# Re-timing of pipeline stages inside the attention steps, and routing indices read one tile further ahead

A Trainium2 kernel in raw Bass, reviewed for correctness before it was run.

## The reference

~~~python
import numpy as np
import jax
import jax.numpy as jnp
def _softmax(x, axis=-1):
    return jax.nn.softmax(x, axis=axis)
def _gelu(x):
    return jax.nn.gelu(x, approximate=True)
def _silu(x):
    return jax.nn.silu(x)
def _sigmoid(x):
    return jax.nn.sigmoid(x)
def _layernorm(x, axis=-1, eps=1e-05):
    m = jnp.mean(x, axis=axis, keepdims=True)
    v = jnp.var(x, axis=axis, keepdims=True)
    return (x - m) / jnp.sqrt(v + eps)
def _scatter_add(tgt, idx, src, axis=0):
    return tgt.at[idx].add(src)
def _segment_sum(src, seg, n):
    return jax.ops.segment_sum(src, seg, n)
kernel_name = 'mk_decoder_postln_d1_seqx_r4_080300'
def setup_inputs(seed: int=0):
    np.random.seed(seed)
    _w = jnp.asarray
    def _rec_inputs():
        import jax
        import jax.numpy as jnp
        _rk = jax.random.key(seed)
        x = -0.0002928 + 1 * jax.random.normal(jax.random.fold_in(_rk, 1), (2, 1024, 256), jnp.float32)
        _lenS = 1024 - jax.random.randint(jax.random.fold_in(_rk, 7), (2,), 0, max(1, 1024 // 4) + 1, jnp.int32)
        _lenS2 = 77 - jax.random.randint(jax.random.fold_in(_rk, 8), (2,), 0, max(1, 77 // 4) + 1, jnp.int32)
        _ctx_1024P = jax.random.normal(jax.random.fold_in(_rk, 11), (2, 16, 256), jnp.float32)
        _ctx_1024c = jax.random.dirichlet(jax.random.fold_in(_rk, 511), 0.3 * jnp.ones((16,), jnp.float32), (2, 77))
        _ctx_1024t = jnp.einsum('bsk,bkd->bsd', _ctx_1024c, _ctx_1024P)
        _ctx_1024t = _ctx_1024t * jax.lax.rsqrt(jnp.mean(jnp.square(_ctx_1024t)) + 1e-12) * 0.953939
        ctx_1024 = -1.39393e-06 + 0.999914 * (_ctx_1024t + 0.3 * jax.random.normal(jax.random.fold_in(_rk, 611), (2, 77, 256), jnp.float32))
        _validS = jnp.arange(1024)[None, :] < _lenS[:, None]
        _validS2 = jnp.arange(77)[None, :] < _lenS2[:, None]
        _causal = jnp.tril(jnp.ones((1024, 1024), dtype=bool))
        mask_1x1xSxS2_bk1 = jnp.broadcast_to(_validS2[0:1, None, None, :], (1, 1, 1024, 77))
        return (x, ctx_1024, mask_1x1xSxS2_bk1)
    x, ctx_1024, mask_1x1xSxS2_bk1 = _rec_inputs()
    def _L0_attn_setup():
        import jax, jax.numpy as jnp
        import numpy as np
        D = 256
        B = 4
        S = 1024
        LN_EPS = 1e-05
        def _layer_norm(x, gamma, beta):
            mu = jnp.mean(x, axis=-1, keepdims=True)
            var = jnp.mean(jnp.square(x - mu), axis=-1, keepdims=True)
            return (x - mu) * jax.lax.rsqrt(var + LN_EPS) * gamma + beta
        key = jax.random.key(seed)
        ks = jax.random.split(key, 5)
        scale = 1.0 / np.sqrt(D)
        return {'hidden_states': jax.random.normal(ks[0], (B, S, D), dtype=jnp.float32), 'attention_mask': jnp.ones((B, S), dtype=jnp.int32), 'Wk': jax.random.normal(ks[1], (D, D), dtype=jnp.float32) * scale, 'bk': jnp.zeros((D,), dtype=jnp.float32), 'Wka': jax.random.normal(ks[2], (D, D), dtype=jnp.float32) * scale, 'bka': jnp.zeros((D,), dtype=jnp.float32), 'Wv': jax.random.normal(ks[3], (D, D), dtype=jnp.float32) * scale, 'bv': jnp.zeros((D,), dtype=jnp.float32), 'gamma': jnp.ones((D,), dtype=jnp.float32), 'beta': jnp.zeros((D,), dtype=jnp.float32)}
    _L0_attn_all = _L0_attn_setup()
    _L0_attn_in = {k: v for k, v in _L0_attn_all.items() if k in ('attention_mask', 'Wk', 'bk', 'Wka', 'bka', 'Wv', 'bv', 'gamma', 'beta')}
    del _L0_attn_all
    def _L0_xattn_setup():
        import jax, jax.numpy as jnp
        import numpy as np
        D_MODEL = 256
        NUM_HEADS = 16
        D_K = D_MODEL // NUM_HEADS
        def _split(x):
            B, S, _ = x.shape
            return x.reshape(B, S, NUM_HEADS, D_K).transpose(0, 2, 1, 3)
        key = jax.random.key(seed)
        ks = jax.random.split(key, 8)
        B, S = (2, 512)
        query = jax.random.normal(ks[0], (B, S, D_MODEL), dtype=jnp.float32)
        k_in = jax.random.normal(ks[1], (B, S, D_MODEL), dtype=jnp.float32)
        value = jax.random.normal(ks[2], (B, S, D_MODEL), dtype=jnp.float32)
        mask = jnp.triu(jnp.ones((S, S), dtype=bool), k=1)[None, None, :, :]
        scale = 1.0 / np.sqrt(D_MODEL)
        W_q = jax.random.normal(ks[3], (D_MODEL, D_MODEL), dtype=jnp.float32) * scale
        W_k = jax.random.normal(ks[4], (D_MODEL, D_MODEL), dtype=jnp.float32) * scale
        W_v = jax.random.normal(ks[5], (D_MODEL, D_MODEL), dtype=jnp.float32) * scale
        W_o = jax.random.normal(ks[6], (D_MODEL, D_MODEL), dtype=jnp.float32) * scale
        return {'query': query, 'key': k_in, 'value': value, 'mask': mask, 'W_q': W_q, 'W_k': W_k, 'W_v': W_v, 'W_o': W_o}
    _L0_xattn_all = _L0_xattn_setup()
    _L0_xattn_in = {k: v for k, v in _L0_xattn_all.items() if k in ('W_q', 'W_k', 'W_v', 'W_o')}
    del _L0_xattn_all
    def _L0_ffn_setup():
        import jax, jax.numpy as jnp
        import numpy as np
        B, S, H = (8, 256, 256)
        FF = 1024
        E = 8
        TOP_K = 2
        LN_EPS = 1e-12
        def _layernorm(x, w, b):
            mu = jnp.mean(x, axis=-1, keepdims=True)
            var = jnp.mean(jnp.square(x - mu), axis=-1, keepdims=True)
            return (x - mu) * jax.lax.rsqrt(var + LN_EPS) * w + b
        key = jax.random.key(seed)
        ks = jax.random.split(key, 8)
        sc_h = 1.0 / np.sqrt(H)
        sc_ff = 1.0 / np.sqrt(FF)
        return {'hidden_states': jax.random.normal(ks[0], (B, S, H), jnp.float32), 'router_w': jax.random.normal(ks[1], (E, H), jnp.float32) * sc_h, 'router_b': jnp.zeros((E,), jnp.float32), 'w1': jax.random.normal(ks[2], (E, FF, H), jnp.float32) * sc_h, 'b1': jax.random.normal(ks[3], (E, FF), jnp.float32) * 0.01, 'w2': jax.random.normal(ks[4], (E, H, FF), jnp.float32) * sc_ff, 'b2': jax.random.normal(ks[5], (E, H), jnp.float32) * 0.01, 'ln_w': jnp.ones((H,), jnp.float32), 'ln_b': jnp.zeros((H,), jnp.float32)}
    _L0_ffn_all = _L0_ffn_setup()
    _L0_ffn_in = {k: v for k, v in _L0_ffn_all.items() if k in ('router_w', 'router_b', 'w1', 'b1', 'w2', 'b2', 'ln_w', 'ln_b')}
    del _L0_ffn_all
    return {'x': x, 'ctx_1024': ctx_1024, 'mask_1x1xSxS2_bk1': mask_1x1xSxS2_bk1, 'L0_attn_attention_mask': _L0_attn_in['attention_mask'], 'L0_attn_Wk': _L0_attn_in['Wk'], 'L0_attn_bk': _L0_attn_in['bk'], 'L0_attn_Wka': _L0_attn_in['Wka'], 'L0_attn_bka': _L0_attn_in['bka'], 'L0_attn_Wv': _L0_attn_in['Wv'], 'L0_attn_bv': _L0_attn_in['bv'], 'L0_attn_gamma': _L0_attn_in['gamma'], 'L0_attn_beta': _L0_attn_in['beta'], 'L0_xattn_W_q': _L0_xattn_in['W_q'], 'L0_xattn_W_k': _L0_xattn_in['W_k'], 'L0_xattn_W_v': _L0_xattn_in['W_v'], 'L0_xattn_W_o': _L0_xattn_in['W_o'], 'L0_ffn_router_w': _L0_ffn_in['router_w'], 'L0_ffn_router_b': _L0_ffn_in['router_b'], 'L0_ffn_w1': _L0_ffn_in['w1'], 'L0_ffn_b1': _L0_ffn_in['b1'], 'L0_ffn_w2': _L0_ffn_in['w2'], 'L0_ffn_b2': _L0_ffn_in['b2'], 'L0_ffn_ln_w': _L0_ffn_in['ln_w'], 'L0_ffn_ln_b': _L0_ffn_in['ln_b']}
def reference(x, ctx_1024, mask_1x1xSxS2_bk1, L0_attn_attention_mask, L0_attn_Wk, L0_attn_bk, L0_attn_Wka, L0_attn_bka, L0_attn_Wv, L0_attn_bv, L0_attn_gamma, L0_attn_beta, L0_xattn_W_q, L0_xattn_W_k, L0_xattn_W_v, L0_xattn_W_o, L0_ffn_router_w, L0_ffn_router_b, L0_ffn_w1, L0_ffn_b1, L0_ffn_w2, L0_ffn_b2, L0_ffn_ln_w, L0_ffn_ln_b):
    import jax
    import jax.numpy as jnp
    def _L0_attn_ref(hidden_states, attention_mask, Wk, bk, Wka, bka, Wv, bv, gamma, beta):
        import jax, jax.numpy as jnp
        import numpy as np
        D = 256
        B = 4
        S = 1024
        LN_EPS = 1e-05
        def _layer_norm(x, gamma, beta):
            mu = jnp.mean(x, axis=-1, keepdims=True)
            var = jnp.mean(jnp.square(x - mu), axis=-1, keepdims=True)
            return (x - mu) * jax.lax.rsqrt(var + LN_EPS) * gamma + beta
        h = _layer_norm(hidden_states, gamma, beta)
        d_model = h.shape[-1]
        keys = jnp.einsum('bsd,ed->bse', h, Wk) + bk
        values = jnp.einsum('bsd,ed->bse', h, Wv) + bv
        key_att = jnp.einsum('bsd,ed->bse', keys, Wka) + bka
        keys_weight = jnp.exp(key_att / jnp.sqrt(jnp.asarray(d_model, h.dtype)))
        keys_weight = keys_weight / jnp.cumsum(keys_weight, axis=1)
        pooled_keys = jnp.cumsum(keys_weight * keys, axis=1)
        return pooled_keys * values
    def _L0_xattn_ref(query, key, value, mask, W_q, W_k, W_v, W_o):
        import jax, jax.numpy as jnp
        import numpy as np
        D_MODEL = 256
        NUM_HEADS = 16
        D_K = D_MODEL // NUM_HEADS
        def _split(x):
            B, S, _ = x.shape
            return x.reshape(B, S, NUM_HEADS, D_K).transpose(0, 2, 1, 3)
        Q = _split(query @ W_q.T)
        K = _split(key @ W_k.T)
        V = _split(value @ W_v.T)
        scores = jnp.einsum('bhqd,bhkd->bhqk', Q, K) / jnp.sqrt(jnp.float32(D_K))
        scores = jnp.where(mask, -jnp.inf, scores)
        attn_w = jax.nn.softmax(scores, axis=-1)
        attn_w = jnp.nan_to_num(attn_w, nan=0.0)
        out = jnp.einsum('bhqk,bhkd->bhqd', attn_w, V)
        B, _, Sq, _ = out.shape
        merged = out.transpose(0, 2, 1, 3).reshape(B, Sq, D_MODEL)
        return merged @ W_o.T
    def _L0_ffn_ref(hidden_states, router_w, router_b, w1, b1, w2, b2, ln_w, ln_b):
        import jax, jax.numpy as jnp
        import numpy as np
        B, S, H = (8, 256, 256)
        FF = 1024
        E = 8
        TOP_K = 2
        LN_EPS = 1e-12
        def _layernorm(x, w, b):
            mu = jnp.mean(x, axis=-1, keepdims=True)
            var = jnp.mean(jnp.square(x - mu), axis=-1, keepdims=True)
            return (x - mu) * jax.lax.rsqrt(var + LN_EPS) * w + b
        b, s, h = hidden_states.shape
        flat = hidden_states.reshape(-1, h)
        logits = flat @ router_w.T + router_b
        topk_vals, topk_idx = jax.lax.top_k(logits, TOP_K)
        topk_w = jax.nn.softmax(topk_vals, axis=-1)
        out = jnp.zeros_like(flat)
        n_exp = w1.shape[0]
        for e in range(n_exp):
            cw = jnp.sum(jnp.where(topk_idx == e, topk_w, 0.0), axis=-1)
            y = jax.nn.gelu(flat @ w1[e].T + b1[e], approximate=False)
            y = y @ w2[e].T + b2[e]
            out = out + y * cw[:, None]
        out = out.reshape(b, s, h) + hidden_states
        return _layernorm(out, ln_w, ln_b)
    x = _layernorm(x + _L0_attn_ref(x, L0_attn_attention_mask, L0_attn_Wk, L0_attn_bk, L0_attn_Wka, L0_attn_bka, L0_attn_Wv, L0_attn_bv, L0_attn_gamma, L0_attn_beta), axis=-1)
    x = _layernorm(x + _L0_xattn_ref(x, ctx_1024, ctx_1024, mask_1x1xSxS2_bk1, L0_xattn_W_q, L0_xattn_W_k, L0_xattn_W_v, L0_xattn_W_o), axis=-1)
    x = _layernorm(x + _L0_ffn_ref(x, L0_ffn_router_w, L0_ffn_router_b, L0_ffn_w1, L0_ffn_b1, L0_ffn_w2, L0_ffn_b2, L0_ffn_ln_w, L0_ffn_ln_b), axis=-1)
    return x
_drawn_inputs = setup_inputs
def setup_inputs(seed=0):
    import zlib
    import numpy as np
    out = dict(_drawn_inputs(seed))
    spreads = {'L0_attn_bk': (0.0, 0.1),
     'L0_attn_bka': (0.0, 2.0),
     'L0_attn_bv': (0.0, 0.1),
     'L0_attn_gamma': (1.0, 0.2),
     'L0_attn_beta': (0.0, 0.1),
     'L0_ffn_router_b': (0.0, 0.1),
     'L0_ffn_ln_w': (1.0, 0.2),
     'L0_ffn_ln_b': (0.0, 0.1)}
    factors = {'L0_ffn_b1': 23.703, 'L0_ffn_b2': 8.0}
    for name, (base, spread) in spreads.items():
        noise = np.random.default_rng([zlib.crc32(name.encode()), seed]).standard_normal(out[name].shape)
        drawn = base * np.exp(spread * noise) if base else spread * noise
        out[name] = jnp.asarray(drawn.astype(out[name].dtype))
    for name, factor in factors.items():
        out[name] = (out[name] * factor).astype(out[name].dtype)
    return out
~~~

## The kernel before

This version passed the check below.

Parts that the change does not touch are left out, as marked.

~~~python
from contextlib import ExitStack
import math
import concourse.bass as bass
from concourse import mybir
F32 = mybir.dt.float32
BF16 = mybir.dt.bfloat16
F16 = mybir.dt.float16
I32 = mybir.dt.int32
U32 = mybir.dt.uint32
U8 = mybir.dt.uint8
ALU = mybir.AluOpType
ACT = mybir.ActivationFunctionType
AX = mybir.AxisListType
P = 128
B, S, D = 2, 1024, 256
T = B * S
KD = D // P
TILES = T // P
CT = 4
CHUNK = CT * P
CPB = S // CHUNK
CHUNKS = T // CHUNK
SC = 77
HEADS, DK = 16, 16
HC = P // DK
HG = 4
VW = DK + 1
HALF = HEADS // 2
BLOCKS = -(-HALF * SC // P)
WIDE = BLOCKS * P
BLOCK_HEADS = tuple(tuple(h for h in range(HALF) if h * SC < (b + 1) * P and (h + 1) * SC > b * P) for b in range(BLOCKS))
UNITS = 2 * CT
RING_U = 3
E, FF = 8, 1024
KF = FF // P
TOPK = 2
SLOT_TILES = TOPK * T // P + E - 1
FIRST = 7
REST = SLOT_TILES - FIRST
LAST_TILE = SLOT_TILES - 1
XS_TILES = REST + 1
PER_E = T // P
COLS = (E - 1) * PER_E + SLOT_TILES + 9
YW_COLS = E * PER_E
EXT = 3
ROW = D + E * EXT
NOWHERE = 4096
SETS = ((0, FIRST), (FIRST, TILES - FIRST))
LAST = len(SETS) - 1
LATER = 32768.0
RANKS_AT = 384
LOGITS_AT = 320
SET_PAIRS = tuple(TOPK * n for _, n in SETS)
MARK_STEPS = 3
TWO = 2
EPS = 1e-5
EPS_FFN = 1e-12
MASKED = -1e30
QUADS = HEADS // 4
STEPS = CT * QUADS
GROUPS = TILES // CT
CONSTS_STEP = 10
RANKS_STEP = (CHUNKS - 1) * STEPS + 2
W1_ROW = KD * FF + KF
RING3 = 3
ROWS = 8
AHEAD = 5
BIASES = 4
IDX = 6
PIECES = ((0, 0, 1), (0, 1, 2), (0, 2, 4)) + tuple((n, j, j + 2) for n in range(1, CHUNKS) for j in (0, 2))
NP = len(PIECES)
LAST_PIECE = tuple(max(p for p in range(NP) if PIECES[p][0] == n) for n in range(CHUNKS))
ENDS_BATCH = tuple(p == LAST_PIECE[n] and n % CPB == CPB - 1 for p, (n, _, _) in enumerate(PIECES))
RPARTS = tuple(min(j1 - j0, KD) for _, j0, j1 in PIECES)
AHEAD_OF_SCORES = {"moments": 23, "normalise": 21, "turn": 17, "keys": 16, "key_weights": 15, "sum": 12, "invert0": 11,
                   "invert1": 10, "values": 10, "pool": 9, "times": 8, "attention": 9, "add": 8, "x1": 7, "x1_turn": 6, "queries": 5}
LATE_OF_LAST = ("add", "x1", "x1_turn", "queries")
FIRST_STEPS = {
    2: {"invert0": 0, "invert1": 1, "pool": 2, "times": 2, "attention": 2, "add": 3, "x1": 4, "x1_turn": 4, "queries": 5},
    3: {"turn": 1, "keys": 2, "key_weights": 3, "sum": 5, "invert0": 6, "invert1": 7, "values": 5, "pool": 8, "times": 9, "attention": 9, "add": 10, "x1": 10, "x1_turn": 11,
        "queries": 12},
    4: {"turn": 8, "keys": 9, "key_weights": 10, "sum": 12, "invert0": 14, "invert1": 15, "values": 13, "pool": 16, "times": 16,
        "attention": 16, "add": 17, "x1": 18, "x1_turn": 19, "queries": 20},
    5: {"moments": 13, "normalise": 14, "turn": 15, "keys": 16, "key_weights": 17, "sum": 20, "invert0": 20, "invert1": 21, "values": 21,
        "pool": 22, "times": 23, "attention": 23, "add": 25, "x1": 26, "x1_turn": 27, "queries": 28}}
def step_of(stage, p):
    if p < 2:
        return None
    if p in FIRST_STEPS:
        return FIRST_STEPS[p].get(stage)
    late = 1 if p == NP - 1 and stage in LATE_OF_LAST else 0
    return (p - 1) * 2 * QUADS - 2 - AHEAD_OF_SCORES[stage] + late
def piece_at(stage, H):
    for p in range(NP):
        if step_of(stage, p) == H:
            return p
    return None
BY_ACT = 3
SUMS_BEFORE_RESIDUAL = step_of("add", 5)
def logits_step(t):
    return min(t * QUADS + STEPS, CHUNKS * STEPS - 1)
def decoder_layer(nc, x, ctxT, maskT, wk, bk, wka, bka, wv, bv, gamma, beta, wq, wxk, wxv, wo,
                  rw, rb, w1b, w2, b2, lnw, lnb, out):
    rows_dram = nc.dram_tensor("token_rows", [1 + T, ROW], F32).ap()
    yw_dram = nc.dram_tensor("weighed_outputs", [1 + COLS * P, D], F32).ap()
    def tiles(rows):
        return rows.rearrange("(t p) d -> p t d", p=P)
    x_rows = tiles(x)
    x2_rows = tiles(rows_dram[1:1 + T, 0:D])
    ext_rows = tiles(rows_dram[1:1 + T, D:ROW])
    yw_cols = yw_dram[1:1 + COLS * P, :].rearrange("(a p) d -> a p d", p=P)
    with ExitStack() as ctx:
        def sb(name, shape, dt=F32):
            return ctx.enter_context(nc.sbuf_tensor(name, shape, dt))
        def sem(name):
            return ctx.enter_context(nc.semaphore(name))
        FRONT = sb("front_then_w1_ring", [P, 12 * 1024])
        W2 = sb("expert_w2", [P, E * KF * D])
        LATE = sb("front_weights_then_tail", [P, 8792])
        SECOND = sb("second_buffers", [P, 3 * 1024])
        R = sb("work", [P, 5888])
        w2_v = W2[:, :].rearrange("p (e k n) -> p e k n", e=E, k=KF)
        def slot(n):
            return FRONT[:, n * 1024:(n + 1) * 1024]
        def by_tile(ap):
            return ap.rearrange("p (j d) -> p j d", j=CT)
        def by_chunk(ap):
            return ap.rearrange("p (k n) -> p k n", k=KD)
        def second(n):
            return SECOND[:, n * 1024:(n + 1) * 1024]
        xc = [by_tile(slot(0)), by_tile(second(0))]
        x1 = [by_tile(slot(10)), by_tile(second(1))]
        qT = [by_chunk(slot(8)), by_chunk(second(2))]
        r2 = slot(11)[:, 0:2 * D].rearrange("p (j d) -> p j d", j=2)
        x2c = slot(11)[:, 2 * D:4 * D].rearrange("p (j d) -> p j d", j=2)
        def tiles_of(p):
# ... lines 137 to 163 left out
        def x1_of(p):
            n, j0, j1 = PIECES[p]
            return x1[n % 2][:, j0:j1]
        def q_of(p):
            n, j0, j1 = PIECES[p]
            return qT[n % 2][:, :, j0 * P:j1 * P]
        off = [0]
        def late(n):
            off[0] += n
            return LATE[:, off[0] - n:off[0]]
        def late_w():
            return late(KD * D).rearrange("p (k n) -> p k n", k=KD)
        wk_s, wka_s, wv_s, wq_s, wxk_s, wxv_s, wo_s = (late_w() for _ in range(7))
        kbd = late(B * HEADS * SC).rearrange("p (b c h k) -> p b c h k", b=B, c=KD, h=HC)
        vblk = late(B * 2 * BLOCKS * HALF * VW).rearrange("p (b u c v) -> p b u c v", b=B, u=2, c=BLOCKS)
        rw_s = late(KD * E).rearrange("p (k e) -> p k e", k=KD)
        rb_s = late(E)
        assert off[0] <= 8792
        b2_s = LATE[:, 0:E * D].rearrange("p (e d) -> p e d", e=E)
# ... lines 183 to 212 left out
        for n in range(2):
            held = (NP, 2)[n]
            norm = {m: sb(f"ln{n}_{m}", [P, held, 2]) for m in ("mdrop", "veps", "rstd", "shift")}
            norm["stats"] = sb(f"ln{n}_stats", [P, held, 2, 6])
# ... lines 217 to 220 left out
        LN1, LN2 = norms
        carry = sb("carry", [P, NP + 2, 2, KD])
        mhalf = sb("minus_half", [P, CT])
        one_c = sb("one", [P, 1])
# ... lines 225 to 228 left out
        ROUTE = sb("routing", [P, 5200])
        at = [0]
        def tmp(*shape, dt=F32):
            n = 1
            for m in shape:
                n *= m
            words = (n + 1) // 2 if dt is F16 else n
            v = ROUTE[:, at[0]:at[0] + words]
            at[0] += words
# ... lines 238 to 285 left out
        passed, colf = tmp(2, XS_TILES), tmp(XS_TILES)
        expert_of, col_of = (tmp(FIRST + XS_TILES, dt=I32) for _ in range(2))
        first_token_of = tmp(P)
        token_of = tmp(COLS)
        load_of = tmp(ROWS, dt=U32)
        w_of = tmp(IDX)
        row_idx = tmp(IDX, 2, dt=U32)
        outer_drop, outer_bias = tmp(1), tmp(1)
        token_pair = tmp(2)
        token_wide = tmp(P)
        same_token = tmp(P)
        minus_one = tmp(TILES - FIRST)
        euler = tmp(TILES - FIRST)
        x2_stats, x2_mv, x2_veps, x2_rstd = tmp(CT, 6), tmp(CT, 2), tmp(CT), tmp(CT)
        x2_drop, x2_shift = tmp(2), tmp(2)
# ... lines 301 to 309 left out
        pa = ctx.enter_context(nc.psum_tensor("psum_a", [P, KD, 512], F32))
        pb = ctx.enter_context(nc.psum_tensor("psum_b", [P, KD, 512], F32))
        pc = ctx.enter_context(nc.psum_tensor("psum_c", [P, KD, 512], F32))
        pv = ctx.enter_context(nc.psum_tensor("psum_v", [P, 512], F32))
        pm = ctx.enter_context(nc.psum_tensor("psum_m", [P, 512], F32))
        def x2_psum(t):
            return pc[:, 0, D:2 * D]
        def logits_psum(t):
            return (pa[:, logits_step(t) % 2] if t < TILES - 3 else pc[:, 0])[:, LOGITS_AT:LOGITS_AT + E]
        def ranks_psum(n):
            return (pa[:, RANKS_STEP % 2] if n == 0 else pc[:, 0])[:, RANKS_AT:RANKS_AT + (SETS[n][1] + 1) * E]
        def table_psum(n):
            return (pb, pc)[n][:, 0, 0:P]
        def xt_psum(t):
            return pb[:, 1, t * D:(t + 1) * D] if t < 2 else pm[:, 0:D]
        def last_tokens_psum():
            return pc[:, 0, D:D + P]
# ... lines 327 to 330 left out
        def key_psum(p):
            return (pc[:, 1, :] if p == 1 else pm if p <= 3 else pb[:, 0, :])[:, 0:tiles_of(p) * D].rearrange("p (k n) -> p k n", k=KD)
        def x1_psum(p):
            return pb[:, 0, 0:tiles_of(p) * D].rearrange("p (k n) -> p k n", k=KD)
        def value_psum(p):
            return (pv if p == 1 else pb[:, 1, :])[:, 0:tiles_of(p) * D].rearrange("p (k n) -> p k n", k=KD)
        def attention_psum(p):
            return pb[:, 1, 0:tiles_of(p) * D].rearrange("p (j d) -> p j d", d=D)
# ... lines 339 to 369 left out
        def _(sp):
# ... lines 371 to 417 left out
            def clear_rows():
                sp.dma_start(tiles(rows_dram[1 + FIRST * P:1 + T, 0:D]),
                             x2_zero.rearrange("p (a d) -> p a d", a=1).to_broadcast([P, TILES - FIRST, D])).then_inc(rows_clear, 16)
                with nc.allow_non_contiguous_dma(reason="24 values of a row"):
                    sp.dma_start(tiles(rows_dram[1 + FIRST * P:1 + T, D:ROW]),
                                 x2_zero[:, 0:E * EXT].rearrange("p (a d) -> p a d", a=1).to_broadcast([P, TILES - FIRST, E * EXT])).then_inc(rows_clear, 16)
            def clear_yw(n):
                sp.dma_start(yw_dram[1 + n * E * P:1 + (n + 1) * E * P, :].rearrange("(a p) d -> p a d", p=P),
                             x2_zero.rearrange("p (a d) -> p a d", a=1).to_broadcast([P, E, D])).then_inc(yw_clear, 16)
            def load_w1(t):
                sp.wait_ge(map_ready, MAPS if t < FIRST else 2 * MAPS)
                e = nc.values_load(expert_of[0:1, t:t + 1], engines=[mybir.EngineType.SP], min_val=0, max_val=E - 1,
                                   skip_runtime_bounds_check_because="the map counts seven comparisons at most")
# ... lines 431 to 467 left out
            for n in range(3):
                sp.wait_ge(yw_out[n], 16 * ((LAST_TILE - 1 + 2 - n) // 3))
                sp.wait_ge(out_done[n], 16 * ((SLOT_TILES + 2 - n) // 3))
        @block.gpsimd
        def _(pool):
# ... lines 473 to 630 left out
            def first_rows_ready():
                pool.wait_ge(table_ready, 1)
                for j in range(2):
                    pool.wait_ge(x2_out[j], (FIRST + 1 - j) // 2 * 16)
                pool.wait_ge(rows_clear, 2 * 16)
                pool.wait_ge(ext_out, 16)
                pool.wait_ge(row0_out, 3 * 16)
            def load_tile(t):
# ... lines 639 to 645 left out
                if t >= ROWS:
                    pool.wait_ge(xl_ready, t - ROWS + 1)
                    pool.wait_ge(var_ready, t - ROWS + 1)
                pool.tensor_copy(load_of[:, t % ROWS:t % ROWS + 1], (first_token_of if t < FIRST else token_of)[:, bass.ds(col, 1)]).then_inc(load_ready, 1)
                pool.wait_ge(load_ready, t + 1)
                pool.indirect_dma_start(xt[t % ROWS], None, rows_dram,
# ... lines 652 to 682 left out
            def load_base(t):
# ... lines 684 to 686 left out
                pool.indirect_dma_start(base[t % 3], None, yw_dram[0:1 + YW_COLS * P, :],
                                        bass.IndirectOffsetOnAxis(row_idx[:, t % IDX, 0:1], 0)).then_inc(base_in[t % 3], 16)
            def add_bias(t):
                pool.wait_ge(xt_in[t % ROWS], 16 * (t // ROWS + 1))
# ... lines 691 to 744 left out
        def _(act):
# ... lines 746 to 780 left out
            def x1_features(p):
                act.wait_ge(x1T_mm, p + 1)
                act.activation(x1T(p), x1_psum(p), ACT.Copy).then_inc(x1T_ready, 1)
            def queries(p):
                act.wait_ge(q_mm, p + 1)
                act.activation(q_of(p), x1_psum(p), ACT.Copy).then_inc(qT_ready, 1)
# ... lines 787 to 846 left out
            def attention_step(H):
# ... lines 848 to 867 left out
                if piece_at("x1", H) is not None and piece_at("x1", H) >= BY_ACT:
                    x1_normalise(piece_at("x1", H))
                if H % QUADS == 2 and H >= 10:
                    x2_normalise((H - 10) // QUADS)
                if H == CHUNKS * STEPS - 2:
# ... lines 873 to 894 left out
            x1_features(0)
            queries(0)
            keys_table(0, 1)
            exponentials(0)
# ... lines 899 to 901 left out
            input_normalise(3)
            queries(1)
            input_normalise(4)
            for H in range(CHUNKS * STEPS):
# ... lines 906 to 918 left out
            def weighed_bias(t):
# ... lines 920 to 926 left out
                act.activation(gb[t % BIASES], b2_s[:, bass.ds(e, 1), :].rearrange("p a d -> p (a d)"), ACT.Copy,
                               scale=w_of[:, t % IDX:t % IDX + 1]).then_inc(gb_ready, 1)
            turned_rows(1)
            output_features(TILES - 3)
# ... lines 931 to 945 left out
            weighed_bias(2)
            for t in range(3, SLOT_TILES):
                hidden(t, 0)
                hidden(t, 1)
                if t + 1 < SLOT_TILES:
                    turned_rows(t + 1)
                if t == FIRST:
                    act.wait_ge(map_ready, 2 * MAPS)
                weighed_bias(t)
# ... lines 955 to 959 left out
        def _(dve):
# ... lines 961 to 995 left out
            def kept_in(p):
                return NP + 1 if ENDS_BATCH[p] else p + 1
            def sum_weights(p):
                dve.wait_ge(kexp_ready, p + 1)
# ... lines 1000 to 1007 left out
            def invert(p, part):
                ks = slice(0, KD) if RPARTS[p] == 1 else slice(part, part + 1)
                dve.reciprocal(kw(p)[:, ks], csum(p)[:, ks]).then_inc(recip_ready, 1)
            def pool_keys(p):
# ... lines 1012 to 1039 left out
            def residual(t):
                j = t % 2
                dve.wait_ge(o_mm, t + 1)
                if t >= 2:
                    dve.wait_ge(x2_ready, t - 1)
                dve.tensor_tensor(r2[:, j, :], pm[:, D:2 * D], x1[t // CT % 2][:, t % CT, :], ALU.add).then_inc(r2_ready, 1)
                dve.wait_ge(r2_ready, t + 1)
                dve.bn_stats(x2_stats[:, j], r2[:, j]).then_inc(x2_step, 1)
# ... lines 1048 to 1073 left out
                                  ALU.mult).then_inc(merged_ready, 1)
            def maximum(H):
                t, quad = divmod(H, QUADS)
                dve.wait_ge(s_mm, H + 1)
                dve.tensor_reduce(smax[:, t % 2, quad * HG:(quad + 1) * HG],
                                  pa[:, H % 2, 0:HG * SC].rearrange("p (h k) -> p h k", h=HG), AX.X, ALU.max,
                                  negate=True).then_inc(max_ready, 1)
            def attention_step(H):
                quad = H % QUADS
                dve.wait_ge(s_mm, H + 1)
                for t_l in range(TILES - 3):
                    if logits_step(t_l) == H:
                        route_logits(t_l)
                if H == RANKS_STEP:
                    first_counts()
                    ranked(0)
                if H >= 2:
                    maximum(H)
                if quad == 2 and H >= 6:
                    normalise_heads((H - 6) // QUADS)
                if H == SUMS_BEFORE_RESIDUAL:
                    x1_moments(5)
                if quad == 1 and H >= 9:
                    residual((H - 9) // QUADS)
                if piece_at("x1", H) is not None and piece_at("x1", H) < BY_ACT:
                    x1_normalise(piece_at("x1", H))
                if piece_at("pool", H) is not None:
                    pool_keys(piece_at("pool", H))
                if piece_at("times", H) is not None:
                    times_values(piece_at("times", H))
                    keep_pool(piece_at("times", H))
                if piece_at("sum", H) is not None:
                    sum_weights(piece_at("sum", H))
                if piece_at("invert0", H) is not None:
                    invert(piece_at("invert0", H), 0)
                if piece_at("invert1", H) is not None:
                    invert(piece_at("invert1", H), 1)
                if piece_at("add", H) is not None and H != SUMS_BEFORE_RESIDUAL:
                    x1_moments(piece_at("add", H))
                if piece_at("moments", H) is not None:
                    input_moments(piece_at("moments", H))
                if H == RANKS_STEP - 9:
                    first_top(0)
                if H == RANKS_STEP - 6:
                    first_hot(0)
                if H == RANKS_STEP - 2:
                    second_choice(0)
                if H == RANKS_STEP:
                    first_map()
                if H == RANKS_STEP + 1:
                    map_of(tbend, spare, FIRST, 0.0)
                    place_later()
                if H == RANKS_STEP + 2:
                    place(0)
                if H == RANKS_STEP + 8:
                    dve.wait_ge(pos_mm, 1)
                    dve.tensor_copy(first_token_of, table_psum(0)).then_inc(table_ready, 1)
                if H == RANKS_STEP + 4:
                    mark_positions(0)
                if H == RANKS_STEP + 5:
                    mark_columns(0)
                if H == RANKS_STEP + 6:
                    mark_tokens(0)
            steps = [0]
            def then(ins):
                steps[0] += 1
                ins.then_inc(route, 1)
                dve.wait_ge(route, steps[0])
            def over_e(ap, nt):
                return ap.rearrange("p (a e) -> p a e", a=1).to_broadcast([P, nt, E])
            def over_t(ap, nt):
                return ap.rearrange("p (t e) -> p t e", e=1).to_broadcast([P, nt, E])
            def top_of(c, src, n):
                t0, nt = SETS[n]
                ts = slice(t0, t0 + nt)
                top = (m1, m2)[c]
                then(dve.tensor_reduce(top[:, ts], src[:, ts], AX.X, ALU.max))
                then(dve.tensor_tensor(cand[:, ts], src[:, ts], over_t(top[:, ts], nt), ALU.is_equal))
                then(dve.tensor_tensor(cand[:, ts], cand[:, ts], over_e(rev, nt), ALU.mult))
            def hot_of(c, n):
                t0, nt = SETS[n]
                ts = slice(t0, t0 + nt)
                then(dve.tensor_reduce(first[:, ts], cand[:, ts], AX.X, ALU.max))
                then(dve.tensor_tensor(hot[c][:, ts], cand[:, ts], over_t(first[:, ts], nt), ALU.is_equal))
            def first_top(n):
                t0, nt = SETS[n]
                dve.wait_ge(lg_ready, t0 + nt)
                dve.wait_ge(route_consts, ROUTE_CONSTS)
                top_of(0, logits, n)
            def first_hot(n):
                t0, nt = SETS[n]
# ... lines 1165 to 1167 left out
            def second_choice(n):
# ... lines 1169 to 1173 left out
                if n < LAST:
                    then(dve.tensor_tensor(both[:, ts], hot[0][:, ts], hot[1][:, ts], ALU.add))
                    with nc.allow_low_precision("counts up to sixteen"):
                        dve.tensor_reduce(both_sum[:, 0], both[:, ts].rearrange("p t e -> p e t"), AX.X, ALU.add).then_inc(chosen, 1)
                else:
                    dve.tensor_tensor(both[:, ts], hot[0][:, ts], hot[1][:, ts], ALU.add).then_inc(chosen, 1)
                dve.wait_ge(chosen, n + 1)
# ... lines 1181 to 1222 left out
            def first_map():
# ... lines 1224 to 1227 left out
                dve.memset(taken_to[:, 0:1], 0.0)
                then(dve.tensor_scalar(taken_to[:, 1:1 + E], tbend, float(FIRST), None, ALU.min))
                then(dve.tensor_tensor(taken, taken_to[:, 1:1 + E], taken_to[:, 0:E], ALU.subtract))
                then(dve.scalar_tensor_tensor(threshold, taken, float(P), slot_base, ALU.mult, ALU.add))
# ... lines 1232 to 1256 left out
            def mark_positions(n):
                if n == 0:
                    dve.wait_ge(qT_ready, NP)
                equal_parts(n, at_pos[n], 0)
            def mark_columns(n):
# ... lines 1262 to 1296 left out
            def row(ins):
                row_steps[0] += 1
                ins.then_inc(row_step, 1)
                dve.wait_ge(row_step, row_steps[0])
            def indices(t):
                e = nc.values_load(expert_of[0:1, t:t + 1], engines=[mybir.EngineType.DVE], min_val=0, max_val=E - 1,
                                   skip_runtime_bounds_check_because="the map counts seven comparisons at most")
                mine = xt[t % ROWS][:, D:ROW].rearrange("p (e m) -> p e m", e=E)[:, bass.ds(e, 1), :].rearrange("p a m -> p (a m)")
                dve.wait_ge(xt_in[t % ROWS], 16 * (t // ROWS + 1))
                dve.tensor_copy(w_of[:, t % IDX:t % IDX + 1], mine[:, 0:1])
                dve.tensor_copy(row_idx[:, t % IDX], mine[:, 1:EXT]).then_inc(idx_ready, 1)
            def add_input(t):
                row(dve.tensor_tensor(gb[t % BIASES], yw[t % 3], xt[t % ROWS][:, 0:D], ALU.add))
            def weigh_output(t):
                dve.wait_ge(gb_ready, t + 1)
                dve.wait_ge(y_mm, t + 1)
                dve.scalar_tensor_tensor(yw[t % 3], y_psum(t), w_of[:, t % IDX:t % IDX + 1], gb[t % BIASES], ALU.mult,
                                         ALU.add).then_inc(yw_ready, 1)
                dve.wait_ge(yw_ready, t + 1)
# ... lines 1316 to 1320 left out
                dve.wait_ge(base_in[t % 3], 16 * (t // 3 + 1))
                row(dve.tensor_tensor(base[t % 3], base[t % 3], gb[t % BIASES], ALU.add))
                variance(base[t % 3], t, 0, EPS_FFN).then_inc(var_ready, 1)
            def inner_row(t):
                dve.wait_ge(rstd_out, t + 1)
                if t >= 3:
                    dve.wait_ge(out_done[t % 3], 16 * (t // 3))
                u = u_rows[t % 3]
                row(dve.scalar_tensor_tensor(u, base[t % 3], out_mv[:, t % 2, 0:1], lnw_s, ALU.subtract, ALU.mult))
                dve.wait_ge(xl_ready, t + 1)
                row(dve.scalar_tensor_tensor(u, u, rstd[:, t % 4, 0:1], xl[t % 2], ALU.mult, ALU.add))
            def inner_norm(t):
                inner_row(t)
                return variance(u_rows[t % 3], t, 1, EPS)
            def outer_norm(t):
                dve.wait_ge(rstd_out, t + 2 if t < LAST_TILE - 1 else 2 * LAST_TILE + 2 - t)
                u = u_rows[t % 3]
                dve.tensor_scalar(u, u, out_mv[:, 2 + t % 2, 0:1], rstd[:, (t + 1) % 4, 1:2], ALU.subtract,
                                  ALU.mult).then_inc(o_ready, 1)
            residual(TILES - 2)
            normalise_heads(TILES - 1)
            x2_normalise(TILES - 2)
            route_logits(TILES - 3)
            indices(0)
            indices(1)
            residual(TILES - 1)
            route_logits(TILES - 2)
            x2_normalise(TILES - 1)
            indices(2)
            weigh_output(0)
            add_input(0)
            route_logits(TILES - 1)
            first_top(LAST)
            first_hot(LAST)
            second_choice(LAST)
            dve.memset(token_of[:, P:COLS], 0.0)
            rest_map()
            ranked(LAST)
            place(LAST)
            dve.wait_ge(ln_in, 2 * 16)
            weigh_output(1)
            add_input(1)
            indices(3)
            indices(4)
            indices(5)
            mark_positions(LAST)
            mark_columns(LAST)
            mark_tokens(LAST)
            sum_row(0)
            row(inner_norm(0))
            sum_row(1)
            later_map()
            dve.wait_ge(pos_mm, LAST + 1)
            dve.tensor_tensor(token_of[:, 0:P], table_psum(LAST), first_token_of, ALU.add).then_inc(table_ready, 1)
            weigh_output(2)
            add_input(2)
            def last_tokens():
                dve.wait_ge(load_ready, SLOT_TILES)
                for n in range(2):
                    at_load = (LAST_TILE - 1 + n) % ROWS
                    last = dve.tensor_copy(token_pair[:, n:n + 1], load_of[:, at_load:at_load + 1])
                row(last)
                dve.tensor_copy(token_wide, token_pair[:, 1:2].to_broadcast([P, P])).then_inc(tokens_wide, 1)
            def mark_same():
                dve.wait_ge(tokens_mm, 1)
                dve.tensor_scalar(same_token, last_tokens_psum(), token_pair[:, 0:1], None, ALU.is_equal).then_inc(same_made, 1)
            def last_input():
                dve.wait_ge(gb_ready, SLOT_TILES)
                row(dve.tensor_tensor(gb[LAST_TILE % BIASES], gb[LAST_TILE % BIASES], xt[LAST_TILE % ROWS][:, 0:D], ALU.add))
            def last_row():
                t = LAST_TILE
                dve.wait_ge(base_in[t % 3], 16 * (t // 3 + 1))
                row(dve.tensor_tensor(gb[t % BIASES], gb[t % BIASES], base[t % 3], ALU.add))
                dve.wait_ge(same_mm, 1)
                row(dve.tensor_tensor(gb[t % BIASES], gb[t % BIASES], last_rows_psum(), ALU.add))
                dve.wait_ge(y_mm, t + 1)
                row(dve.scalar_tensor_tensor(base[t % 3], y_psum(t), w_of[:, t % IDX:t % IDX + 1], gb[t % BIASES], ALU.mult, ALU.add))
                variance(base[t % 3], t, 0, EPS_FFN).then_inc(var_ready, 1)
            for t in range(2, LAST_TILE):
                row(inner_norm(t - 1))
                outer_norm(t - 2)
                if t + 2 == FIRST:
                    dve.wait_ge(map_ready, 2 * MAPS)
                if 5 < t + 2 < SLOT_TILES:
                    indices(t + 2)
                if t == LAST_TILE - 2:
                    last_tokens()
                if t == LAST_TILE - 1:
                    mark_same()
                    last_input()
                if t > 2:
                    weigh_output(t)
                    add_input(t)
                sum_row(t)
            last_row()
            inner_row(LAST_TILE - 1)
            inner_norm(LAST_TILE).then_inc(var_ready, 1)
            variance(u_rows[(LAST_TILE - 1) % 3], LAST_TILE - 1, 1, EPS).then_inc(var_ready, 1)
            outer_norm(LAST_TILE)
            outer_norm(LAST_TILE - 1)
        @block.tensor
        def _(pe):
            def context_keys():
                pe.wait_ge(ctx_in, 3 * 16)
                for c in range(KD):
                    for k in range(KD):
                        last = pe.matmul(pa[:, c, 0:B * SC], wxk_s[:, k, c * P:(c + 1) * P],
                                         ctx_s[:, k].rearrange("p b n -> p (b n)"), start=(k == 0), stop=(k == KD - 1))
                last.then_inc(ctx_mm, 1)
            def context_values():
                for b in range(B):
                    for k in range(KD):
                        last = pe.matmul(pc[0:SC, 0, b * D:(b + 1) * D], ctx_s[:, k, b, :], wxv_s[:, k, :],
                                         start=(k == 0), stop=(k == KD - 1))
                last.then_inc(ctx_mm, 1)
            pe.wait_ge(made, MADE)
            def stay_warm(dst, n):
                for _ in range(n):
                    pe.matmul(dst, ident[:, :], ident[:, :], start=True, stop=True)
            stay_warm(pa[:, 1, 0:P], WARM)
            def project(dst, w, src):
                for c in range(KD):
                    for k in range(KD):
                        last = pe.matmul(dst[:, c, :], w[:, k, c * P:(c + 1) * P], src[:, k, :], start=(k == 0),
                                         stop=(k == KD - 1))
                return last
            def to_features(dst, src, nt):
                for j in range(nt):
                    for k in range(KD):
                        last = pe.transpose(dst[:, k, j * P:(j + 1) * P], src[:, j, k * P:(k + 1) * P], ident[:, :])
# ... lines 1451 to 1483 left out
            def x1_features(p):
                pe.wait_ge(x1_ready, p + 1)
                if p >= 3:
                    pe.wait_ge(kexp_ready, min(p + 2, NP))
                elif p >= 1:
                    pe.wait_ge(qT_ready, p)
                to_features(x1_psum(p), x1_of(p), tiles_of(p)).then_inc(x1T_mm, 1)
            def queries(p):
                pe.wait_ge(x1T_ready, p + 1)
                if p == 0:
# ... lines 1494 to 1511 left out
            def scores(H):
# ... lines 1513 to 1527 left out
                for t in range(TILES - 3):
                    if logits_step(t) == H:
                        route_logits(t)
                if H == RANKS_STEP:
                    ranks(0)
                dst = pa[:, H % 2, 0:HG * SC]
# ... lines 1534 to 1538 left out
            def turn_probs(H):
# ... lines 1540 to 1542 left out
                if H % 2 == 0:
                    if h % QUADS == 0 and H >= STEPS - QUADS:
                        output_features((H - STEPS + QUADS) // QUADS)
                    if u >= 1:
                        pe.wait_ge(pT_ready, 2 * (u - 1) + 1)
                    for c in range(2):
                        last = pe.transpose(pc[:, 0, c * P:(c + 1) * P], prob[:, u % RING_U, c * P:(c + 1) * P], ident[:, :])
                else:
                    if u >= 1:
                        pe.wait_ge(pT_ready, 2 * u)
# ... lines 1553 to 1555 left out
            def weigh_values(u):
                half, t = u % 2, u // 2
                pe.wait_ge(pT_ready, 2 * u + 2)
                if u == 0:
                    pe.wait_ge(v_in, 16 * sum(len(h) for h in BLOCK_HEADS))
                    pe.wait_ge(own_made, 3 + 2 * B)
                if half == 0 and t >= 1:
                    pe.wait_ge(merged_ready, t)
                width = HALF * VW
                for c in range(BLOCKS):
                    v0, v1 = (0, width) if c == 0 else (BLOCK_HEADS[c][0] * VW, (BLOCK_HEADS[c][-1] + 1) * VW)
                    last = pe.matmul(pv[:, half * width + v0:half * width + v1], probT[:, u % RING_U, c, :],
                                     vblk[:, t // (CPB * CT), half, c, v0:v1], start=(c == 0), stop=(c == BLOCKS - 1))
# ... lines 1569 to 1584 left out
            def attention_step(H):
                turn_probs(H)
                if H + 2 < CHUNKS * STEPS:
                    scores(H + 2)
                if H % 2 == 0 and H >= 2:
                    weigh_values(H // 2 - 1)
                if H % QUADS == 2 and H >= 6:
                    turn_heads((H - 6) // QUADS)
                if piece_at("attention", H) is not None:
                    turn_attention(piece_at("attention", H))
                if piece_at("x1_turn", H) is not None:
                    x1_features(piece_at("x1_turn", H))
                if piece_at("turn", H) is not None:
                    normalised(piece_at("turn", H))
                if piece_at("keys", H) is not None:
                    keys(piece_at("keys", H))
                if piece_at("key_weights", H) is not None:
                    key_weights(piece_at("key_weights", H))
                if piece_at("queries", H) is not None:
                    queries(piece_at("queries", H))
                if piece_at("values", H) is not None:
                    values(piece_at("values", H))
                if H % QUADS == 3 and H >= 7:
                    project_out((H - 7) // QUADS)
                if H == RANKS_STEP + 6:
                    mark_pairs(0)
                if H == CHUNKS * STEPS - 3:
# ... lines 1612 to 1653 left out
            stay_warm(pa[:, 1, 0:P], 2)
            queries(0)
            stay_warm(pa[:, 1, 0:P], 1)
            scores(0)
# ... lines 1658 to 1666 left out
            def up(t, n):
                dst = (pb, pa)[t % 2]
                w1 = w1_ring[t % RING3][:, 0:KD * FF].rearrange("p (k f) -> p k f", k=KD)
                pe.wait_ge(w1_in[t % RING3], (t // RING3 + 1) * 16)
                pe.wait_ge(xt_ready, 2 if (t, n) == (0, 1) else t + 1)
                if (t, n) == (1, 1):
                    pe.wait_ge(lg_ready, TILES - 3)
# ... lines 1674 to 1738 left out
MADE = 8
WARM = 9
ROUTE_CONSTS = 18
MAPS = 2
def kernel(**inputs):
# ... lines 1744 to 1767 left out
    args = {n: nc.dram_tensor(f"in_{n}", v.shape, mybir.dt.from_np(v.dtype), kind="ExternalInput").ap()
            for n, v in arrays.items()}
    result = nc.dram_tensor("out", (T, D), F32, kind="ExternalOutput").ap()
# ... lines 1771 to 1774 left out
~~~

## The change

The change moves several stages of the interleaved attention loop to steps where their inputs should already be waiting. The later stages of piece 4 and of the last piece start one step later, and the second expert choice of the first token set starts one step earlier. In the expert loop the vector engine picks up each tile's weights and row indices three tiles ahead instead of two. The index rings grow from 6 to 8 slots to hold them.

~~~diff
--- before.py
+++ after.py
@@ -65,31 +65,31 @@
 RING3 = 3
 ROWS = 8
 AHEAD = 5
 BIASES = 4
-IDX = 6
+IDX = 8
 PIECES = ((0, 0, 1), (0, 1, 2), (0, 2, 4)) + tuple((n, j, j + 2) for n in range(1, CHUNKS) for j in (0, 2))
 NP = len(PIECES)
 LAST_PIECE = tuple(max(p for p in range(NP) if PIECES[p][0] == n) for n in range(CHUNKS))
 ENDS_BATCH = tuple(p == LAST_PIECE[n] and n % CPB == CPB - 1 for p, (n, _, _) in enumerate(PIECES))
 RPARTS = tuple(min(j1 - j0, KD) for _, j0, j1 in PIECES)
 AHEAD_OF_SCORES = {"moments": 23, "normalise": 21, "turn": 17, "keys": 16, "key_weights": 15, "sum": 12, "invert0": 11,
                    "invert1": 10, "values": 10, "pool": 9, "times": 8, "attention": 9, "add": 8, "x1": 7, "x1_turn": 6, "queries": 5}
-LATE_OF_LAST = ("add", "x1", "x1_turn", "queries")
+LATE_OF_LAST = {"attention": 1, "add": 2, "x1": 2, "x1_turn": 2, "queries": 2}
 FIRST_STEPS = {
     2: {"invert0": 0, "invert1": 1, "pool": 2, "times": 2, "attention": 2, "add": 3, "x1": 4, "x1_turn": 4, "queries": 5},
     3: {"turn": 1, "keys": 2, "key_weights": 3, "sum": 5, "invert0": 6, "invert1": 7, "values": 5, "pool": 8, "times": 9, "attention": 9, "add": 10, "x1": 10, "x1_turn": 11,
         "queries": 12},
     4: {"turn": 8, "keys": 9, "key_weights": 10, "sum": 12, "invert0": 14, "invert1": 15, "values": 13, "pool": 16, "times": 16,
-        "attention": 16, "add": 17, "x1": 18, "x1_turn": 19, "queries": 20},
+        "attention": 16, "add": 17, "x1": 19, "x1_turn": 20, "queries": 21},
     5: {"moments": 13, "normalise": 14, "turn": 15, "keys": 16, "key_weights": 17, "sum": 20, "invert0": 20, "invert1": 21, "values": 21,
         "pool": 22, "times": 23, "attention": 23, "add": 25, "x1": 26, "x1_turn": 27, "queries": 28}}
 def step_of(stage, p):
     if p < 2:
         return None
     if p in FIRST_STEPS:
         return FIRST_STEPS[p].get(stage)
-    late = 1 if p == NP - 1 and stage in LATE_OF_LAST else 0
+    late = LATE_OF_LAST.get(stage, 0) if p == NP - 1 else 0
     return (p - 1) * 2 * QUADS - 2 - AHEAD_OF_SCORES[stage] + late
 def piece_at(stage, H):
     for p in range(NP):
         if step_of(stage, p) == H:
@@ -1115,9 +1115,9 @@
                 if H == RANKS_STEP - 9:
                     first_top(0)
                 if H == RANKS_STEP - 6:
                     first_hot(0)
-                if H == RANKS_STEP - 2:
+                if H == RANKS_STEP - 3:
                     second_choice(0)
                 if H == RANKS_STEP:
                     first_map()
                 if H == RANKS_STEP + 1:
@@ -1362,8 +1362,9 @@
             add_input(1)
             indices(3)
             indices(4)
             indices(5)
+            indices(6)
             mark_positions(LAST)
             mark_columns(LAST)
             mark_tokens(LAST)
             sum_row(0)
@@ -1398,12 +1399,12 @@
                 variance(base[t % 3], t, 0, EPS_FFN).then_inc(var_ready, 1)
             for t in range(2, LAST_TILE):
                 row(inner_norm(t - 1))
                 outer_norm(t - 2)
-                if t + 2 == FIRST:
+                if t + 3 == FIRST:
                     dve.wait_ge(map_ready, 2 * MAPS)
-                if 5 < t + 2 < SLOT_TILES:
-                    indices(t + 2)
+                if 6 < t + 3 < SLOT_TILES:
+                    indices(t + 3)
                 if t == LAST_TILE - 2:
                     last_tokens()
                 if t == LAST_TILE - 1:
                     mark_same()
~~~

## The check

The check is the build for the chip, then a run in the instruction-level simulator with its race detector on. The run must end, and the outputs must be finite and agree with the reference within bounds. The ways it can end:

A. it passes
B. a data race: two accesses to the same memory (SBUF, PSUM or DRAM) that nothing orders, a PSUM bank conflict among them
C. a semaphore race: a wait that different increments can meet, or an increment or clear that is not ordered with a wait and can change what the wait sees
D. deadlock or hang: instructions wait on each other for ever, whether the build finds the cycle, the simulator stops, or the run times out
E. NaN or inf turns up in an output or on the way
F. wrong values: finite, but they differ from the reference by more than the check allows
G. a read of memory that was never written or still holds another tile's data, or an access out of bounds
H. the build refuses the kernel: no space, an operand or instruction that the hardware rules do not allow, or a check of the builder such as low-precision accumulation
I. the chip stops the program with an error

## The review, before the run

The constants are CHUNKS·STEPS = 64, NP = 9, RANKS_STEP = 50, SLOT_TILES = 39 and FIRST = 7. A vector step H needs `s_mm` H+1. `scores(H)` is issued in tensor step H-2, so as far as `s_mm` goes a tensor step may, after its scores, wait on a vector step one or two later.

**Piece 4, bank `pb[:, 0]` (least trusted).** `x1_psum(p)` is `pb[:, 0, ...]`, and `key_psum(p)` is also `pb[:, 0, :]` for p >= 4. Queries return through `x1_psum` (`act.activation(q_of(p), x1_psum(p), ...)`).

`x1_features(p)` waits on `kexp_ready, min(p + 2, NP)`, so the key weights of p+1 evidently use this bank too.

The body of `normalised(p)`, stage "turn", is not shown. It needs 2·2·128 = 512 fp32 columns, a whole bank.
- `pa` holds scores and logits, `pc` the turned probabilities, `pv` the weighted values, and `pm` the output projection.
- In `pb[:, 1]`, turn 4 at step 8 would land between values 3 (step 5) and their reader, times 3 (vector step 9). Turns 7 and 8 would collide with attention 6 and 7 in the same steps.
- `pb[:, 0]` fits everywhere.

The old order in that bank was:
- turn 5 at 15, keys 16, key weights 17;
- x1_turn 4 at 19, queries 4 at 20;
- turn 6 at 21, keys 6 at 22.

In the old schedule queries(p-2) always precede turn(p): 5 before 8, 12 before 15, 20 before 21, 28 before 29, 33 before 37.

The change puts x1_turn 4 at 20 and queries 4 at 21, while turn 6 stays at 21. The tensor `attention_step` tests "turn", "keys", "key_weights" and only then "queries". Step 21 therefore issues `normalised(6)` before `queries(4)`.

To reuse the bank, `normalised(6)` must wait for the scalar engine's copy of piece 4's queries, which is `qT_ready` >= 5. No earlier wait supplies this. `scores(23)`, in step 21, is tile 5 and needs only piece 3, and `scores(24)` comes in step 22.

That fifth increment follows `act.wait_ge(q_mm, p + 1)` with p = 4, and the matmuls that raise `q_mm` to 5 sit behind the blocked tensor engine. The scalar engine waits for the tensor engine and the tensor engine for the scalar engine. The vector engine then stops on `s_mm`.

Without such a wait, the queries would overwrite the transposes in the same bank.

**Last piece.** Attention is at 46, add 48, x1 49, x1_turn 50, queries 51. Times 8 on the vector engine is at 46. `scores(56)`, the first user, is in tensor step 54. `mark_positions(0)` waits `qT_ready, NP` at vector step 54. These are in order, and no later turn uses the bank.

**Second choice.** It runs at 47, after first_top at 41 and first_hot at 44. Logits 6 arrive at 40. `ranks(0)` in tensor step 48 reads `both` after `chosen`. Safe.

**Index rings.** At trip t the slot of t+3 replaces that of t-5; before, t+2 replaced t-4. Reuse distance grows, so the readers of `w_of` and `row_idx` gain slack. Trips 4 to 35 write indices 7 to 38, and 0 to 6 come before the loop, so each tile is covered once. The `map_ready` wait moves to t = 4, ahead of `indices(7)`.

**Row loads.** `indices(6)` now waits for tile 6's rows before `mark_positions(LAST)`. Tile 6 belongs to the first set and needs no slot release (`t >= ROWS` is false). The order of Pool's opening loads is not shown, so a second circular wait is possible there. For u = t+3 the load needs `var_ready` >= t-4, already reached.

**Space and numerics.** The rings add 2 + 4 = 6 words to `ROUTE`. Its remaining room is not shown. No arithmetic or dtype changes.

Chances: A 15%, B 9%, C 1%, D 71%, E 0.5%, F 1.5%, G 0.5%, H 1%, I 0.5%.

Forecast: D.

## The result

The version deadlocked.

~~~text
DeadlockException: Deadlock detected!
simulate(): machine quiescent with 45 timeline(s) still parked — deadlock:
  core 0 I-112: parked on SemWait { wait: SyncWait { sync_type: semaphore, id: 173, ant_name: Some("x2_ready"), wait_mode: sem_ge_imm, wait_value: Some(4), wait_reg: None }, receive_overhead_ns: 0 }
  core 0 I-1131: parked on SemWait { wait: SyncWait { sync_type: semaphore, id: 102, ant_name: Some("ln0_var_ready"), wait_mode: sem_ge_imm, wait_value: Some(8), wait_reg: None }, receive_overhead_ns: 35 }
  core 0 I-1133: parked on DeviceAcquire { device: Engine { engine: Pool, component: WAIT_STAGE }, role: OTHER, parts: DeviceParts { mask: 65535, mode: 0 } }
  core 0 I-1135: parked on DeviceAcquire { device: Engine { engine: Pool, component: WAIT_STAGE }, role: OTHER, parts: DeviceParts { mask: 65535, mode: 0 } }
  core 0 I-1136: parked on DeviceAcquire { device: Engine { engine: Pool, component: WAIT_STAGE }, role: OTHER, parts: DeviceParts { mask: 65535, mode: 0 } }
  core 0 I-1138: parked on DeviceAcquire { device: Engine { engine: Pool, component: WAIT_STAGE }, role: OTHER, parts: DeviceParts { mask: 65535, mode: 0 } }
  core 0 I-2798: parked on SemWait { wait: SyncWait { sync_type: semaphore, id: 155, ant_name: Some("q_mm"), wait_mode: sem_ge_imm, wait_value: Some(5), wait_reg: None }, receive_overhead_ns: 8 }
  core 0 I-2800: parked on DeviceAcquire { device: Engine { engine: Activation, component: WAIT_STAGE }, role: OTHER, parts: DeviceParts { mask: 65535, mode: 0 } }
  core 0 I-2801: parked on DeviceAcquire { device: Engine { engine: Activation, component: WAIT_STAGE }, role: OTHER, parts: DeviceParts { mask: 65535, mode: 0 } }
  core 0 I-2804: parked on DeviceAcquire { device: Engine { engine: Activation, component: WAIT_STAGE }, role: OTHER, parts: DeviceParts { mask: 65535, mode: 0 } }
  core 0 I-4701: parked on SemWait { wait: SyncWait { sync_type: semaphore, id: 148, ant_name: Some("v_mm"), wait_mode: sem_ge_imm, wait_value: Some(6), wait_reg: None }, receive_overhead_ns: 7 }
  core 0 I-4702: parked on DeviceAcquire { device: Engine { engine: DVE, component: WAIT_STAGE }, role: OTHER, parts: DeviceParts { mask: 65535, mode: 0 } }
  core 0 I-4703: parked on DeviceAcquire { device: Engine { engine: DVE, component: WAIT_STAGE }, role: OTHER, parts: DeviceParts { mask: 65535, mode: 0 } }
  core 0 I-4705: parked on DeviceAcquire { device: Engine { engine: DVE, component: WAIT_STAGE }, role: OTHER, parts: DeviceParts { mask: 65535, mode: 0 } }
[cut]
~~~

## The repair

A later version passed the same check. Against the failing version:

~~~diff
--- before.py
+++ after.py
@@ -74,19 +74,19 @@
 RPARTS = tuple(min(j1 - j0, KD) for _, j0, j1 in PIECES)
 AHEAD_OF_SCORES = {"moments": 23, "normalise": 21, "turn": 17, "keys": 16, "key_weights": 15, "sum": 12, "invert0": 11,
                    "invert1": 10, "values": 10, "pool": 9, "times": 8, "attention": 9, "add": 8, "x1": 7, "x1_turn": 6, "queries": 5}
 LATE_OF_LAST = {"attention": 1, "add": 2, "x1": 2, "x1_turn": 2, "queries": 2}
 FIRST_STEPS = {
     2: {"invert0": 0, "invert1": 1, "pool": 2, "times": 2, "attention": 2, "add": 3, "x1": 4, "x1_turn": 4, "queries": 5},
     3: {"turn": 1, "keys": 2, "key_weights": 3, "sum": 5, "invert0": 6, "invert1": 7, "values": 5, "pool": 8, "times": 9, "attention": 9, "add": 10, "x1": 10, "x1_turn": 11,
         "queries": 12},
     4: {"turn": 8, "keys": 9, "key_weights": 10, "sum": 12, "invert0": 14, "invert1": 15, "values": 13, "pool": 16, "times": 16,
-        "attention": 16, "add": 17, "x1": 19, "x1_turn": 20, "queries": 21},
+        "attention": 16, "add": 17, "x1": 18, "x1_turn": 19, "queries": 20},
     5: {"moments": 13, "normalise": 14, "turn": 15, "keys": 16, "key_weights": 17, "sum": 20, "invert0": 20, "invert1": 21, "values": 21,
         "pool": 22, "times": 23, "attention": 23, "add": 25, "x1": 26, "x1_turn": 27, "queries": 28}}
 def step_of(stage, p):
     if p < 2:
         return None
     if p in FIRST_STEPS:
         return FIRST_STEPS[p].get(stage)
     late = LATE_OF_LAST.get(stage, 0) if p == NP - 1 else 0
     return (p - 1) * 2 * QUADS - 2 - AHEAD_OF_SCORES[stage] + late
~~~

## Why

The fault is the new row for piece 4 in `FIRST_STEPS`: `"attention": 16, "add": 17, "x1": 19, "x1_turn": 20, "queries": 21`. It moves `queries(4)` on the tensor engine from step 20 to step 21.

Piece 6 has no row there, so its turn step is (6-1)·2·4 - 2 - 17 = 21. Both pieces now meet in tensor step 21. Piece 5 also has `"values": 21`.

The order inside that step is fixed by the tensor engine's `attention_step`:
1. `turn_probs(21)`
2. `scores(H + 2)`, that is `scores(23)`
3. `normalised(6)`, by `piece_at("turn", H)`
4. `queries(4)`, by `piece_at("queries", H)`
5. `values(5)`, by `piece_at("values", H)`

In the version before, `queries(4)` ran in step 20, one step ahead of `normalised(6)`.

The scalar engine's `queries(p)` begins with `act.wait_ge(q_mm, p + 1)`, and its activation then raises `qT_ready`. For p = 4 that is a wait for `q_mm` 5, which the tensor engine's `queries(4)` should supply; the lines that raise `q_mm` are not printed. The tool shows exactly this wait parked: `q_mm` with `wait_value: Some(5)`.

`normalised(6)` stands earlier in tensor order. The account that fits is that it waits for the scalar engine to release piece 4's bank, probably `qT_ready` at 5. The scalar engine in turn waits for matmuls that stand behind `normalised(6)`.

The other parked engines fit a stop at that point:
- The vector engine is parked on `v_mm` 6, which fits `values(5)`, last in the list. `scores(23)` comes before the block and lets it into its step 23, where `times_values(5)` falls.
- `ln0_var_ready` 8, on Pool, fits piece 7. `input_moments(7)` is at step 48 - 2 - 23 = 23, after `times_values(5)` in the vector step.
- `x2_ready` 4 fits tile 3, whose `x2_normalise` on the scalar engine is at step 22.

The repair changes one line. It restores `"x1": 18, "x1_turn": 19, "queries": 20`, so the fifth `q_mm` is issued before `normalised(6)` and the wait can be met. This cures the order. No wait was removed.

`LATE_OF_LAST`, the earlier `second_choice(0)`, `IDX = 8` and the indices read three tiles ahead all stay in the passing version, so they do not cause the deadlock by themselves.

The evidence does not settle the tensor engine's own wait: the body of `normalised` is not printed, and the tool list is cut before any tensor entry. The bank (`pb[:, 0]`) is inferred. Whether `queries` alone had to move back, with `x1` at 19 and `x1_turn` at 20 kept, was not run. Testing "queries" ahead of "turn" in the dispatch was also not run.

## On a chip

It would hang on a chip too, since the waits are part of the program and neither the tensor nor the scalar engine could go on. The Trainium skill, "Debugging Trainium Hangs", names an unsatisfiable set of semaphore waits as a cause of kernel hangs, and "TensorE: Matmul & The Clock Gate" says matmuls stay in program order, so `queries(4)` could not overtake. No run on a chip is shown.

## The review in hindsight

The forecast of D was right. The deciding step was to compute piece 6's turn step as 21 and then read the dispatch order: "Step 21 therefore issues `normalised(6)` before `queries(4)`." The check that every old `queries(p-2)` precedes turn(p) supported it. The tool's `q_mm` wait for 5 is the scalar half of the predicted cycle.

One detail was wrong: "The vector engine then stops on `s_mm`." The review had itself noted that `scores(23)` is in step 21, and the dispatch places it ahead of `normalised(6)`. So `s_mm` reaches 24 and the vector engine enters step 23. It then stops on `v_mm` 6, because `values(5)` is in the same tensor step behind the block. Going through all pieces due at step 21, piece 5 included, would have pointed to this, though the body of `times_values` is not printed.

The doubt about `indices(6)`, "a second circular wait is possible there", is closed by the repair, which keeps that line and passes.

## What to carry to other kernels

When a table of step numbers decides the issue order, recompute after each edit which stages of which pieces fall in the same step. Then read the order of the tests inside that step, because it decides which stage is issued first on an in-order engine. A stage moved by a single step can land behind a stage that depends on it through another engine, and the two engines then wait on each other. Look above all at entries set by hand next to entries from a formula, as with piece 4 and piece 6 here.
